# A change to a kernel

A Trainium2 kernel in Tile for eight cores. Each change is traced through the code before it is run; then its result is given, and at the end why.

## The reference

~~~python
import numpy as np
import jax
import jax.numpy as jnp
def _softmax(x, axis=-1):
    return jax.nn.softmax(x, axis=axis)
def _gelu(x):
    return jax.nn.gelu(x, approximate=True)
def _silu(x):
    return jax.nn.silu(x)
def _sigmoid(x):
    return jax.nn.sigmoid(x)
def _layernorm(x, axis=-1, eps=1e-5):
    m = jnp.mean(x, axis=axis, keepdims=True)
    v = jnp.var(x, axis=axis, keepdims=True)
    return (x - m) / jnp.sqrt(v + eps)
def _scatter_add(tgt, idx, src, axis=0):
    return tgt.at[idx].add(src)
def _segment_sum(src, seg, n):
    return jax.ops.segment_sum(src, seg, n)
kernel_name = 'mk_conv_seq_d1_conv_nchw1024_735131'
def setup_float32(seed: int = 0):
    np.random.seed(seed)
    _w = jnp.asarray
    def _rec_inputs():
        import jax
        import jax.numpy as jnp
        _gk = jax.random.key(0)
        x = -0.0003929 + 0.9999 * jax.random.normal(jax.random.fold_in(_gk, 1), (16, 1024, 32, 32), jnp.float32)
        return x
    x = _rec_inputs()
    def _L0_conv_setup():
        import jax, jax.numpy as jnp
        import numpy as np
        import math
        B, CIN, CP, H, W = (16, 1024, 512, 32, 32)
        ORDER = 2
        GAMMA = 0.0001
        EPS = 1e-05
        def _rbf_kernel(t, p, g):
            b, c, h, w = t.shape
            n = c * h * w
            tf = t.reshape(b, n)
            pf = p.reshape(b, n)
            gf = g.reshape(b, n)
            beta = math.exp(-2.0 * GAMMA)
            alphas = [math.sqrt((2.0 * GAMMA) ** o / math.factorial(o) * beta) for o in range(ORDER + 1)]
            t_taylor = jnp.stack([jnp.float32(a) * tf ** o for o, a in enumerate(alphas)], axis=1)
            p_taylor = jnp.stack([jnp.float32(a) * pf ** o for o, a in enumerate(alphas)], axis=1)
            att = jnp.einsum('bkn,bn->bk', p_taylor, gf)
            out = jnp.einsum('bk,bkn->bn', att, t_taylor)
            return out.reshape(b, c, h, w)
        key = jax.random.key(0)
        k = jax.random.split(key, 5)
        x = jax.random.normal(k[0], (B, CIN, H, W), dtype=jnp.float32)
        s_in = 1.0 / math.sqrt(CIN)
        s_p = 1.0 / math.sqrt(CP)
        Wt = jax.random.normal(k[1], (CP, CIN), dtype=jnp.float32) * s_in
        Wp = jax.random.normal(k[2], (CP, CIN), dtype=jnp.float32) * s_in
        Wg = jax.random.normal(k[3], (CP, CIN), dtype=jnp.float32) * s_in
        Wz = jax.random.normal(k[4], (CIN, CP), dtype=jnp.float32) * s_p
        gn_w = jnp.ones((CIN,), dtype=jnp.float32)
        gn_b = jnp.zeros((CIN,), dtype=jnp.float32)
        return {'x': x, 'Wt': Wt, 'Wp': Wp, 'Wg': Wg, 'Wz': Wz, 'gn_w': gn_w, 'gn_b': gn_b}
    _L0_conv_all = _L0_conv_setup()
    _L0_conv_in = {k: v for k, v in _L0_conv_all.items() if k in ('Wt', 'Wp', 'Wg', 'Wz', 'gn_w', 'gn_b', )}
    del _L0_conv_all
    return {
        "x": x,
        "L0_conv_Wt": _L0_conv_in["Wt"],
        "L0_conv_Wp": _L0_conv_in["Wp"],
        "L0_conv_Wg": _L0_conv_in["Wg"],
        "L0_conv_Wz": _L0_conv_in["Wz"],
        "L0_conv_gn_w": _L0_conv_in["gn_w"],
        "L0_conv_gn_b": _L0_conv_in["gn_b"],
    }
def reference_float32(x, L0_conv_Wt, L0_conv_Wp, L0_conv_Wg, L0_conv_Wz, L0_conv_gn_w, L0_conv_gn_b):
    import jax
    import jax.numpy as jnp
    def _L0_conv_ref(x, Wt, Wp, Wg, Wz, gn_w, gn_b):
        import jax, jax.numpy as jnp
        import numpy as np
        import math
        B, CIN, CP, H, W = (16, 1024, 512, 32, 32)
        ORDER = 2
        GAMMA = 0.0001
        EPS = 1e-05
        def _rbf_kernel(t, p, g):
            b, c, h, w = t.shape
            n = c * h * w
            tf = t.reshape(b, n)
            pf = p.reshape(b, n)
            gf = g.reshape(b, n)
            beta = math.exp(-2.0 * GAMMA)
            alphas = [math.sqrt((2.0 * GAMMA) ** o / math.factorial(o) * beta) for o in range(ORDER + 1)]
            t_taylor = jnp.stack([jnp.float32(a) * tf ** o for o, a in enumerate(alphas)], axis=1)
            p_taylor = jnp.stack([jnp.float32(a) * pf ** o for o, a in enumerate(alphas)], axis=1)
            att = jnp.einsum('bkn,bn->bk', p_taylor, gf)
            out = jnp.einsum('bk,bkn->bn', att, t_taylor)
            return out.reshape(b, c, h, w)
        t = jnp.einsum('oc,bchw->bohw', Wt, x)
        p = jnp.einsum('oc,bchw->bohw', Wp, x)
        g = jnp.einsum('oc,bchw->bohw', Wg, x)
        y = _rbf_kernel(t, p, g)
        z = jnp.einsum('oc,bchw->bohw', Wz, y)
        mu = jnp.mean(z, axis=(1, 2, 3), keepdims=True)
        var = jnp.mean((z - mu) ** 2, axis=(1, 2, 3), keepdims=True)
        zn = (z - mu) * jax.lax.rsqrt(var + EPS)
        zn = zn * gn_w[None, :, None, None] + gn_b[None, :, None, None]
        return zn + x
    def _gn(v, G=32, eps=1e-5):
        B_, C_, H_, W_ = v.shape
        g = v.reshape(B_, G, C_ // G, H_, W_)
        m = jnp.mean(g, axis=(2, 3, 4), keepdims=True)
        s = jnp.var(g, axis=(2, 3, 4), keepdims=True)
        return ((g - m) / jnp.sqrt(s + eps)).reshape(v.shape)
    def _ln_c(v, eps=1e-6):
        m = jnp.mean(v, axis=1, keepdims=True)
        s = jnp.var(v, axis=1, keepdims=True)
        return (v - m) / jnp.sqrt(s + eps)
    def _ln_t(v, eps=1e-5):
        m = jnp.mean(v, axis=-1, keepdims=True)
        s = jnp.var(v, axis=-1, keepdims=True)
        return (v - m) / jnp.sqrt(s + eps)
    def _to_tokens(v):
        B_, C_, H_, W_ = v.shape
        return v.reshape(B_, C_, H_ * W_).transpose(0, 2, 1)
    def _from_tokens(t, like):
        B_, C_, H_, W_ = like.shape
        return t.transpose(0, 2, 1).reshape(B_, C_, H_, W_)
    x = _L0_conv_ref(x, L0_conv_Wt, L0_conv_Wp, L0_conv_Wg, L0_conv_Wz, L0_conv_gn_w, L0_conv_gn_b)
    return x
_drawn_inputs = setup_float32
def setup_float32(seed=0):
    import zlib
    import numpy as np
    out = dict(_drawn_inputs(seed))
    spreads = {'L0_conv_gn_w': (1.0, 0.2), 'L0_conv_gn_b': (0.0, 0.1)}
    factors = {'L0_conv_Wt': 8.0, 'L0_conv_Wp': 8.0}
    for name, (base, spread) in spreads.items():
        noise = np.random.default_rng([zlib.crc32(name.encode()), seed]).standard_normal(out[name].shape)
        drawn = base * np.exp(spread * noise) if base else spread * noise
        out[name] = jnp.asarray(drawn.astype(out[name].dtype))
    for name, factor in factors.items():
        out[name] = (out[name] * factor).astype(out[name].dtype)
    return out
def setup_inputs():
    return {k: jnp.asarray(v).astype(jnp.bfloat16) for k, v in setup_float32(0).items()}
def reference(**inputs):
    out = reference_float32(**{k: v.astype(jnp.float32) for k, v in inputs.items()})
    return jax.tree.map(lambda v: v.astype(jnp.bfloat16), out)
~~~

## The kernel

This version passes the check below.

~~~python
import math
import numpy as np
import concourse.bass as bass
from concourse import mybir
from concourse.libnrt import PhysicalAddress, get_dma_mask_from_physical
from concourse.masks import make_identity
from concourse.replica_groups import logical_to_physical_core_id
BF = mybir.dt.bfloat16
F32 = mybir.dt.float32
ALU = mybir.AluOpType
ACTF = mybir.ActivationFunctionType
ET = mybir.EngineType
GAMMA = 0.0001
EPS = 1e-05
BETA = math.exp(-2.0 * GAMMA)
ALPHA2 = [((2.0 * GAMMA) ** o) / math.factorial(o) * BETA for o in range(3)]
NW = 8
PX = 256
KC = 8
IB = 4
JB = 8
NSLOT = 2
TOTAL = 1024.0 * 1024.0
ORDER = [(n, i) for h in (0, 2) for n in "pg" for i in (h, h + 1)] + [("t", i) for i in range(IB)]
def input_shard_spec():
    return {"x": ("core_a", None, ("core_b", "hbm"), None)}
def _route(arm):
    rank = arm.logical % 8
    parity = arm.pa.node_id & 1
    dst = logical_to_physical_core_id(arm.logical - rank, parity, trn_type="TRN2")
    mask = get_dma_mask_from_physical(arm.pa.phys, dst)
    return rank, PhysicalAddress.from_phys(dst), mask
def kernel(tc, ins, outs):
    nc = tc.nc
    x, out = ins["x"], outs[0]
    xv = x.rearrange("b (k p) h w -> b p k (h w)", p=128)
    ov = out.rearrange("b (j p) h w -> b p j (h w)", p=128)
    wp, wg, wt, wz = (ins["L0_conv_W" + c] for c in "pgtz")
    groups = [list(range(8))]
    tab = np.zeros((8, 8, 128), np.float32)
    for a in range(8):
        tab[a, (a // 4) * 4:(a // 4) * 4 + 4] = 1.0
    masks = nc.inline_tensor(tab, name="quad_masks")
    att_scale = np.array([[ALPHA2[0], ALPHA2[1], ALPHA2[2]] * 2], np.float32)
    z_scale = np.array([[128.0 / TOTAL, 128.0 / TOTAL, 1.0 / TOTAL]], np.float32)
    scales = nc.inline_tensor(np.concatenate([att_scale, z_scale], axis=1), name="stat_scales")
    from contextlib import ExitStack
    with ExitStack() as es:
        const = es.enter_context(tc.sbuf_pool(name="const", bufs=1))
        nat = es.enter_context(tc.sbuf_pool(name="nat", bufs=1))
        work = es.enter_context(tc.sbuf_pool(name="work", bufs=2))
        small = es.enter_context(tc.sbuf_pool(name="small", bufs=3))
        ps = es.enter_context(tc.psum_pool(name="ps", bufs=7))
        pss = es.enter_context(tc.psum_pool(name="pss", bufs=1))
        ident = const.tile([128, 128], BF, name="ident")
        warm = const.tile([128, 512], BF, name="warm")
        nc.vector.memset(warm[:], 0.0)
        make_identity(nc, ident[:])
        ones = const.tile([128, 1], F32, name="ones")
        nc.vector.memset(ones[:], 1.0)
        xs = [const.tile([128, KC, PX], BF, name=f"x{w}") for w in range(NW)]
        wT = {n: const.tile([128, IB, KC, 128], BF, name=f"wT_{n}") for n in "pgt"}
        wzT = const.tile([128, JB, IB, 128], BF, name="wzT")
        natw = {n: nat.tile([128, IB, 1024], BF, name=f"nat_{n}") for n in "pgt"}
        natz = nat.tile([128, JB, 512], BF, name="nat_z")
        gnw = const.tile([128, JB], BF, name="gnw")
        gnb = const.tile([128, JB], BF, name="gnb")
        mask = const.tile([8, 128], F32, name="mask")
        scl = const.tile([1, 9], F32, name="scl")
        rs = const.tile([128, JB], F32, name="rs")
        attg = [const.tile([8, 6], F32, name=f"attg{w}") for w in range(NW)]
        zg = [const.tile([8, 3], F32, name=f"zg{w}") for w in range(NW)]
        arow = [const.tile([1, 6], F32, name=f"arow{w}") for w in range(NW)]
        zrow = [const.tile([1, 3], F32, name=f"zrow{w}") for w in range(NW)]
        recv = [const.tile([128, 7, JB * PX], BF, name=f"recv{s}") for s in range(NSLOT)]
        srcs = {"p": wp, "g": wg, "t": wt}
        wview = {n: srcs[n].rearrange("(i p) c -> p i c", p=128) for n in srcs}
        nc.sync.dma_start(out=natw["p"][:, 0, :], in_=wview["p"][:, 0, :])
        nc.sync.dma_start(out=xs[0][:, 0:4], in_=xv[0, :, 0:4])
        nc.sync.dma_start(out=xs[0][:, 4:8], in_=xv[0, :, 4:8])
        for n, i in ORDER[1:]:
            nc.sync.dma_start(out=natw[n][:, i, :], in_=wview[n][:, i, :])
        nc.sync.dma_start(out=xs[1][:], in_=xv[1])
        zv = wz.rearrange("(j p) c -> p j c", p=128)
        nc.sync.dma_start(out=natz[:, 0:4], in_=zv[:, 0:4])
        nc.sync.dma_start(out=natz[:, 4:8], in_=zv[:, 4:8])
        pid = nc.sync.partition_id()
        nc.sync.dma_start(out=mask[:], in_=masks[bass.ds(pid, 1)].rearrange("a r f -> (a r) f"))
        nc.sync.dma_start(out=scl[:], in_=scales[:, :])
        with nc.allow_non_contiguous_dma(reason="1024 parameters"):
            nc.sync.dma_start(out=gnw[:], in_=ins["L0_conv_gn_w"].rearrange("(j p) -> p j", p=128))
            nc.sync.dma_start(out=gnb[:], in_=ins["L0_conv_gn_b"].rearrange("(j p) -> p j", p=128))
        for w in range(2, NW):
            nc.sync.dma_start(out=xs[w][:], in_=xv[w])
        shared = [t[:] for t in attg + zg + recv]
        cc = es.enter_context(tc.collective(replica_groups=groups, shared_outs=shared, sems=8 * NW + 1))
        att_sem, z_sem, credit_sem = (cc.sems[k * NW:(k + 1) * NW] for k in range(3))
        out_sem = {(w, h, d): cc.sems[3 * NW + 4 * w + 2 * h + d]
                   for w in range(NW) for h in range(2) for d in range(2)}
        own_sem = cc.sems[7 * NW]
        sent_sem = cc.sems[7 * NW + 1:8 * NW + 1]
        own = [0]
        es.enter_context(tc.manual_schedule(engines={ET.PE, ET.DVE, ET.Activation}))
        flip = [0]
        def evac(dst, src):
            flip[0] ^= 1
            if flip[0]:
                nc.vector.tensor_copy(dst, src)
            else:
                nc.scalar.copy(dst, src)
        def transpose_w(n, i):
            pt = ps.tile([128, KC, 128], BF, name="pt", tag="mm")
            for k in range(KC):
                nc.tensor.transpose(pt[:, k, :], natw[n][:, i, k * 128:(k + 1) * 128], ident[:])
            evac(wT[n][:, i], pt[:])
        def transpose_z(h):
            pt = ps.tile([128, 2, IB, 128], BF, name="pt", tag="mm")
            for jj in range(2):
                for i in range(IB):
                    nc.tensor.transpose(pt[:, jj, i, :], natz[:, 2 * h + jj, i * 128:(i + 1) * 128], ident[:])
            evac(wzT[:, 2 * h:2 * h + 2], pt[:])
        def row_sums(js):
            for j in js:
                junk = work.tile([128, 512], BF, name="junk")
                nc.scalar.activation(junk[:], natz[:, j, :], ACTF.Identity, accum_out=rs[:, j:j + 1])
        st = {}
        def proj_block(n, w, i):
            if i % 2 == 0:
                st[w][n] = ps.tile([128, 2, PX], F32, name="pp", tag="mm")
            pt = st[w][n]
            for k in range(KC):
                nc.tensor.matmul(pt[:, i % 2, :], lhsT=wT[n][:, i, k, :], rhs=xs[w][:, k, :],
                                 start=(k == 0), stop=(k == KC - 1))
        def pg_stats(w, h):
            a, pp, pg_ = st[w]["att"], st[w]["p"], st[w]["g"]
            gs = work.tile([128, 2, PX], F32, name="gs")
            nc.scalar.activation(gs[:], pg_[:], ACTF.Identity, accum_out=a[:, 3 * h:3 * h + 1])
            m = work.tile([128, 2, PX], F32, name="pgm")
            nc.vector.scalar_tensor_tensor(out=m[:], in0=pp[:], scalar=1.0, in1=gs[:], op0=ALU.mult,
                                           op1=ALU.mult, accum_out=a[:, 3 * h + 1:3 * h + 2])
            m2 = work.tile([128, 2, PX], BF, name="pgm2")
            nc.vector.scalar_tensor_tensor(out=m2[:], in0=pp[:], scalar=1.0, in1=m[:], op0=ALU.mult,
                                           op1=ALU.mult, accum_out=a[:, 3 * h + 2:3 * h + 3])
        def fold_send(stat, n, scale, gath, sem, row):
            pt = pss.tile([128, 16], F32, name="pst", tag="small")
            nc.tensor.matmul(pt[0:1, 0:n], lhsT=ones[:], rhs=stat[:], start=True, stop=True)
            nc.vector.tensor_tensor(out=row[:], in0=pt[0:1, 0:n], in1=scale, op=ALU.mult)
            inc = cc.remote_dma_broadcast_einops(gath[:], row[:], remote_sem=sem, repeat="R p f -> S (R p) f",
                                                 local_sem=own_sem)
            own[0] += nc.gpsimd.remote_dma_broadcast_local_sem_inc
            cc.wait_inc(sem, inc, acquire=[gath[:]])
        def att_fold(w):
            fold_send(st[w]["att"], 6, scl[:, 0:6], attg[w], att_sem[w], arow[w])
        def z_fold(w):
            fold_send(st[w]["zst"], 3, scl[:, 6:9], zg[w], z_sem[w], zrow[w])
        def att_recv(w):
            pt = pss.tile([128, 16], F32, name="pst", tag="small")
            nc.tensor.matmul(pt[:, 0:6], lhsT=mask[:], rhs=attg[w][:], start=True, stop=True)
            c = small.tile([128, 3], F32, name="coef")
            nc.vector.tensor_reduce(out=c[:], in_=pt[:, 0:6].rearrange("p (h c) -> p c h", h=2),
                                    op=ALU.add, axis=mybir.AxisListType.X)
            t = st[w]["tt"]
            u = work.tile([128, IB, PX], BF, name="u")
            y = work.tile([128, IB, PX], BF, name="y")
            for h in range(2):
                s = slice(2 * h, 2 * h + 2)
                nc.vector.tensor_scalar(out=u[:, s], in0=t[:, s], scalar1=c[:, 2:3], scalar2=c[:, 1:2],
                                        op0=ALU.mult, op1=ALU.add)
                nc.vector.tensor_tensor(out=y[:, s], in0=u[:, s], in1=t[:, s], op=ALU.mult)
            st[w]["y"], st[w]["c"] = y, c
        def z_block(w, j):
            if j == 0:
                st[w]["z"] = work.tile([128, JB, PX], BF, name="z")
                st[w]["zs"] = small.tile([128, JB, 6], F32, name="zs")
            if j % 2 == 0:
                st[w]["pz"] = ps.tile([128, 2, PX], F32, name="pz", tag="mm")
            y, z, zs, pt = (st[w][n] for n in ("y", "z", "zs", "pz"))
            for i in range(IB):
                nc.tensor.matmul(pt[:, j % 2, :], lhsT=wzT[:, j, i, :], rhs=y[:, i, :],
                                 start=(i == 0), stop=(i == IB - 1))
            if j % 2:
                for jj in (j - 1, j):
                    nc.vector.bn_stats(out=zs[:, jj, :], in_=pt[:, jj % 2, :])
                nc.scalar.copy(z[:, j - 1:j + 1], pt[:])
        def z_stats(w):
            zs = st[w]["zs"]
            b = st[w]["b"] = small.tile([128, JB], F32, name="bias")
            nc.vector.tensor_scalar(out=b[:], in0=rs[:], scalar1=st[w]["c"][:, 0:1], scalar2=None, op0=ALU.mult)
            zst = small.tile([128, 3], F32, name="zst")
            v = zs[:].rearrange("p j (h c) -> p j h c", c=3)
            mp = small.tile([128, JB, 2], F32, name="mp")
            nc.vector.scalar_tensor_tensor(out=mp[:], in0=v[:, :, :, 1], scalar=1.0,
                                           in1=b[:].unsqueeze(2).broadcast_to([128, JB, 2]),
                                           op0=ALU.mult, op1=ALU.add, accum_out=zst[:, 0:1])
            sq = small.tile([128, JB, 2], F32, name="sq")
            nc.vector.scalar_tensor_tensor(out=sq[:], in0=mp[:], scalar=1.0, in1=mp[:],
                                           op0=ALU.mult, op1=ALU.mult, accum_out=zst[:, 1:2])
            nc.vector.tensor_reduce(out=zst[:, 2:3], in_=v[:, :, :, 2], op=ALU.add, axis=mybir.AxisListType.XY)
            st[w]["zst"] = zst
        def z_recv(w):
            pt = pss.tile([128, 16], F32, name="pst", tag="small")
            nc.tensor.matmul(pt[:, 0:3], lhsT=mask[:], rhs=zg[w][:], start=True, stop=True)
            s = small.tile([128, 3], F32, name="zsum")
            nc.vector.tensor_copy(s[:], pt[:, 0:3])
            r = small.tile([128, 2], F32, name="rstd")
            nc.vector.scalar_tensor_tensor(out=r[:, 0:1], in0=s[:, 0:1], scalar=s[:, 0:1], in1=s[:, 1:2],
                                           op0=ALU.mult, op1=ALU.subtract)
            nc.vector.scalar_tensor_tensor(out=r[:, 0:1], in0=s[:, 2:3], scalar=EPS, in1=r[:, 0:1],
                                           op0=ALU.add, op1=ALU.subtract)
            nc.scalar.activation(r[:, 0:1], r[:, 0:1], ACTF.Sqrt)
            nc.vector.reciprocal(r[:, 1:2], r[:, 0:1])
            A = small.tile([128, JB], F32, name="A")
            nc.vector.tensor_scalar(out=A[:], in0=gnw[:], scalar1=r[:, 1:2], scalar2=None, op0=ALU.mult)
            B = small.tile([128, JB], F32, name="B")
            nc.vector.scalar_tensor_tensor(out=B[:], in0=st[w]["b"][:], scalar=s[:, 0:1], in1=A[:],
                                           op0=ALU.subtract, op1=ALU.mult)
            nc.vector.tensor_tensor(out=B[:], in0=B[:], in1=gnb[:], op=ALU.add)
            st[w]["A"], st[w]["B"] = A, B
            st[w]["o"] = work.tile([128, JB, PX], BF, name="o")
        def scale(w, j, on_act):
            z, A, B = st[w]["z"], st[w]["A"], st[w]["B"]
            if on_act:
                nc.scalar.activation(z[:, j], z[:, j], ACTF.Identity, bias=B[:, j:j + 1], scale=A[:, j:j + 1])
            else:
                nc.vector.tensor_scalar(out=z[:, j], in0=z[:, j], scalar1=A[:, j:j + 1], scalar2=B[:, j:j + 1],
                                        op0=ALU.mult, op1=ALU.add)
        def add_x(w, s_):
            nc.vector.tensor_tensor(out=st[w]["o"][:, s_], in0=st[w]["z"][:, s_], in1=xs[w][:, s_], op=ALU.add)
        def credit(w):
            if NSLOT <= w < NW:
                st.setdefault("credit", {})[w] = cc.remote_sem_update_broadcast(
                    credit_sem[w], release=[recv[w % NSLOT][:]], local_sem=own_sem)
                own[0] += st["credit"][w].ins.local_sem_inc()
        def ship(w, parts=((0, JB),)):
            slot, o = recv[w % NSLOT], st[w]["o"]
            of = o[:].rearrange("p j f -> p (j f)")
            if w >= NSLOT:
                cc.wait_inc(credit_sem[w], st["credit"][w].ins.remote_sem_inc(), block_collective=True)
            def sent(v, n):
                cc.wait_inc(sent_sem[v], n, acquire_for_writing=[st[v]["o"][:]], block_collective=True)
            for arm in tc.SwitchCoreId([ET.Pool, ET.SP], n=256):
                rank, pa, emask = _route(arm)
                if rank:
                    engines = bin(emask).count("1")
                    if w:
                        sent(w - 1, engines)
                    for h, (j0, j1) in enumerate(parts):
                        f = slice(j0 * PX, j1 * PX)
                        cc.remote_dma(slot[:, rank - 1, f], of[:, f], remote_sem=out_sem[w, h, rank // 4], pid=pa.pnc,
                                      routing_id=pa.rid, dma_engine_mask=emask, local_sem=sent_sem[w])
                    if w == NW - 1:
                        sent(w, engines * len(parts))
                    continue
                total = [0, 0]
                for r in range(1, 8):
                    src = logical_to_physical_core_id(arm.logical + r, arm.pa.node_id & 1, trn_type="TRN2")
                    total[r // 4] += bin(get_dma_mask_from_physical(src, arm.pa.phys)).count("1")
                def take(h, d):
                    j0, j1 = parts[h]
                    f = slice(j0 * PX, j1 * PX)
                    ranks = range(4 * d + (d == 0), 4 * d + 4)
                    cc.wait_inc(out_sem[w, h, d], total[d], acquire=[slot[:, ranks[0] - 1:ranks[-1], f]])
                    for r in ranks:
                        nc.sync.dma_start(out=ov[d * NW + w, :, j0:j1, (r % 4) * PX:(r % 4 + 1) * PX],
                                          in_=slot[:, r - 1, f].rearrange("p (j f) -> p j f", f=PX))
                for h, (j0, j1) in enumerate(parts):
                    nc.sync.dma_start(out=ov[w, :, j0:j1, 0:PX], in_=o[:, j0:j1])
                for h in range(len(parts)):
                    take(h, 0)
                for h in range(len(parts)):
                    take(h, 1)
        def run(hooks, k):
            for f, *args in hooks.get(k, ()):
                f(*args)
        def project(w, hooks, first=False):
            st[w] = {"att": small.tile([128, 6], F32, name="att")}
            pend = {}
            if first:
                for n, i in ORDER[:2]:
                    transpose_w(n, i)
            for idx, (n, i) in enumerate(ORDER):
                proj_block(n, w, i)
                if first and idx + 2 < len(ORDER):
                    transpose_w(*ORDER[idx + 2])
                if i % 2:
                    h = i // 2
                    pend[n, h] = st[w][n]
                    if n == "g":
                        st[w]["p"] = pend["p", h]
                        pg_stats(w, h)
                    elif n == "t":
                        if h == 0:
                            st[w]["tt"] = work.tile([128, IB, PX], BF, name="t", bufs=3)
                        nc.scalar.copy(st[w]["tt"][:, i - 1:i + 1], st[w][n][:])
                run(hooks, idx)
        def zphase(w):
            for j in range(JB):
                z_block(w, j)
            z_stats(w)
        def scales(w, js, every):
            for j in js:
                scale(w, j, j % every != 0)
        for _ in range(6):
            pt = ps.tile([128, 512], F32, name="pw", tag="mm")
            nc.tensor.matmul(pt[:], lhsT=warm[:, 0:128], rhs=warm[:], start=True, stop=True)
        L = slice(0, 4), slice(4, 8)
        project(0, {9: [(att_fold, 0)]}, first=True)
        for w in range(1, NW):
            hooks = {k: [] for k in range(12)}
            if w == 1:
                for h in range(4):
                    hooks[h].append((transpose_z, h))
                hooks[1].append((row_sums, range(0, 4)))
                hooks[3].append((row_sums, range(4, 8)))
            if w >= 2:
                hooks[2].append((add_x, w - 2, L[0]))
                hooks[3] += [(add_x, w - 2, L[1]), (ship, w - 2)]
            hooks[2].insert(0, (att_recv, w - 1))
            hooks[4].append((zphase, w - 1))
            hooks[6] += [(z_fold, w - 1), (credit, w - 1)]
            hooks[9].append((att_fold, w))
            hooks[11] += [(z_recv, w - 1), (scales, w - 1, range(JB), 4)]
            project(w, hooks)
        add_x(w - 1, L[0])
        add_x(w - 1, L[1])
        ship(w - 1)
        credit(w)
        att_recv(w)
        zphase(w)
        z_fold(w)
        z_recv(w)
        for h in range(2):
            scales(w, range(4 * h, 4 * h + 4), 2)
            add_x(w, L[h])
        ship(w, parts=((0, 4), (4, 8)))
        cc.wait_inc(own_sem, own[0], acquire_for_writing=[t[:] for t in arow + zrow], block_collective=True)
~~~

## The check

Each version is built for the chip and then run in the instruction-level simulator with its race detector on. The run must end, and the outputs must be finite and agree with the reference within bounds. A version can fail by a data race, a semaphore race, a deadlock, NaN or inf, wrong values, a read of memory that it has not written, or a refusal by the build. The simulator fills memory that was never written with NaN and refuses most reads of bytes that still belong to an earlier tile. Tile gives a tile its slot at its first write; tiles of one tag take their slots in the order in which the code first writes them, while other ready work may be reordered; a deadlock over slots is found when the kernel is built.

## Change 1, to the kernel above

~~~diff
--- before.py
+++ after.py
@@ -19,11 +19,20 @@
 KC = 8
 IB = 4
 JB = 8
-NSLOT = 2
+NSLOT = 3
 TOTAL = 1024.0 * 1024.0
+CLASSES = [(1,), (2, 4), (3, 5), (6,), (7,)]
+NCLS = len(CLASSES)
+FIRST = [(n, i) for n in "pgt" for i in range(IB)]
 ORDER = [(n, i) for h in (0, 2) for n in "pg" for i in (h, h + 1)] + [("t", i) for i in range(IB)]
 def input_shard_spec():
-    return {"x": ("core_a", None, ("core_b", "hbm"), None)}
+    chip = ("core_a", "core_b", "hbm")
+    return {
+        "x": ("core_a", None, ("core_b", "hbm"), None),
+        "L0_conv_Wg": (None, chip),
+        "L0_conv_Wt": (None, chip),
+        "L0_conv_Wz": (chip, None),
+    }
 def _route(arm):
     rank = arm.logical % 8
     parity = arm.pa.node_id & 1
@@ -59,31 +68,34 @@
         ones = const.tile([128, 1], F32, name="ones")
         nc.vector.memset(ones[:], 1.0)
         xs = [const.tile([128, KC, PX], BF, name=f"x{w}") for w in range(NW)]
-        wT = {n: const.tile([128, IB, KC, 128], BF, name=f"wT_{n}") for n in "pgt"}
-        wzT = const.tile([128, JB, IB, 128], BF, name="wzT")
-        natw = {n: nat.tile([128, IB, 1024], BF, name=f"nat_{n}") for n in "pgt"}
-        natz = nat.tile([128, JB, 512], BF, name="nat_z")
+        wTp = const.tile([128, IB, KC, 128], BF, name="wTp")
+        wTx = {n: const.tile([128, KC, 512], BF, name=f"wT_{n}") for n in "gt"}
+        wzx = const.tile([128, JB, 516], BF, name="wzT")
+        natp = nat.tile([128, IB, 1024], BF, name="nat_p")
+        natx = {n: nat.tile([128, IB, 128], BF, name=f"nat_{n}") for n in "gtz"}
+        part = {n: nat.tile([128, 516 if n == "z" else 512], BF, name=f"part_{n}") for n in "gtz"}
+        nc.vector.memset(part["z"][:, 512:516], 0.0)
         gnw = const.tile([128, JB], BF, name="gnw")
         gnb = const.tile([128, JB], BF, name="gnb")
         mask = const.tile([8, 128], F32, name="mask")
         scl = const.tile([1, 9], F32, name="scl")
-        rs = const.tile([128, JB], F32, name="rs")
+        rs = wzx[:, :, 512:514].bitcast(F32).rearrange("p j f -> p (j f)")
         attg = [const.tile([8, 6], F32, name=f"attg{w}") for w in range(NW)]
         zg = [const.tile([8, 3], F32, name=f"zg{w}") for w in range(NW)]
         arow = [const.tile([1, 6], F32, name=f"arow{w}") for w in range(NW)]
         zrow = [const.tile([1, 3], F32, name=f"zrow{w}") for w in range(NW)]
         recv = [const.tile([128, 7, JB * PX], BF, name=f"recv{s}") for s in range(NSLOT)]
-        srcs = {"p": wp, "g": wg, "t": wt}
-        wview = {n: srcs[n].rearrange("(i p) c -> p i c", p=128) for n in srcs}
-        nc.sync.dma_start(out=natw["p"][:, 0, :], in_=wview["p"][:, 0, :])
+        pview = wp.rearrange("(i p) c -> p i c", p=128)
+        nc.sync.dma_start(out=natp[:, 0, :], in_=pview[:, 0, :])
+        nc.sync.dma_start(out=natx["g"][:], in_=wg.rearrange("(i p) c -> p i c", p=128))
         nc.sync.dma_start(out=xs[0][:, 0:4], in_=xv[0, :, 0:4])
         nc.sync.dma_start(out=xs[0][:, 4:8], in_=xv[0, :, 4:8])
-        for n, i in ORDER[1:]:
-            nc.sync.dma_start(out=natw[n][:, i, :], in_=wview[n][:, i, :])
+        nc.sync.dma_start(out=natp[:, 1, :], in_=pview[:, 1, :])
+        nc.sync.dma_start(out=natx["t"][:], in_=wt.rearrange("(i p) c -> p i c", p=128))
+        nc.sync.dma_start(out=natx["z"][:], in_=wz.rearrange("p (i c) -> p i c", c=128))
+        for i in (2, 3):
+            nc.sync.dma_start(out=natp[:, i, :], in_=pview[:, i, :])
         nc.sync.dma_start(out=xs[1][:], in_=xv[1])
-        zv = wz.rearrange("(j p) c -> p j c", p=128)
-        nc.sync.dma_start(out=natz[:, 0:4], in_=zv[:, 0:4])
-        nc.sync.dma_start(out=natz[:, 4:8], in_=zv[:, 4:8])
         pid = nc.sync.partition_id()
         nc.sync.dma_start(out=mask[:], in_=masks[bass.ds(pid, 1)].rearrange("a r f -> (a r) f"))
         nc.sync.dma_start(out=scl[:], in_=scales[:, :])
@@ -92,13 +104,14 @@
             nc.sync.dma_start(out=gnb[:], in_=ins["L0_conv_gn_b"].rearrange("(j p) -> p j", p=128))
         for w in range(2, NW):
             nc.sync.dma_start(out=xs[w][:], in_=xv[w])
-        shared = [t[:] for t in attg + zg + recv]
-        cc = es.enter_context(tc.collective(replica_groups=groups, shared_outs=shared, sems=8 * NW + 1))
-        att_sem, z_sem, credit_sem = (cc.sems[k * NW:(k + 1) * NW] for k in range(3))
-        out_sem = {(w, h, d): cc.sems[3 * NW + 4 * w + 2 * h + d]
-                   for w in range(NW) for h in range(2) for d in range(2)}
-        own_sem = cc.sems[7 * NW]
-        sent_sem = cc.sems[7 * NW + 1:8 * NW + 1]
+        shared = [t[:] for t in attg + zg + recv + [wTx["g"], wTx["t"], wzx]]
+        nsem = 3 * NW + 1 + NW + 3 + NCLS * (NW + 1)
+        cc = es.enter_context(tc.collective(replica_groups=groups, shared_outs=shared, sems=nsem))
+        pool = iter(cc.sems)
+        att_sem, z_sem, credit_sem, sent_sem = ([next(pool) for _ in range(NW)] for _ in range(4))
+        own_sem = next(pool)
+        gather_sem = {n: next(pool) for n in "gtz"}
+        out_sem = {(w, h, c): next(pool) for w in range(NW) for h in range(1 + (w == NW - 1)) for c in range(NCLS)}
         own = [0]
         es.enter_context(tc.manual_schedule(engines={ET.PE, ET.DVE, ET.Activation}))
         flip = [0]
@@ -108,28 +121,33 @@
                 nc.vector.tensor_copy(dst, src)
             else:
                 nc.scalar.copy(dst, src)
-        def transpose_w(n, i):
+        def transpose_p(i):
             pt = ps.tile([128, KC, 128], BF, name="pt", tag="mm")
             for k in range(KC):
-                nc.tensor.transpose(pt[:, k, :], natw[n][:, i, k * 128:(k + 1) * 128], ident[:])
-            evac(wT[n][:, i], pt[:])
-        def transpose_z(h):
-            pt = ps.tile([128, 2, IB, 128], BF, name="pt", tag="mm")
-            for jj in range(2):
-                for i in range(IB):
-                    nc.tensor.transpose(pt[:, jj, i, :], natz[:, 2 * h + jj, i * 128:(i + 1) * 128], ident[:])
-            evac(wzT[:, 2 * h:2 * h + 2], pt[:])
-        def row_sums(js):
-            for j in js:
-                junk = work.tile([128, 512], BF, name="junk")
-                nc.scalar.activation(junk[:], natz[:, j, :], ACTF.Identity, accum_out=rs[:, j:j + 1])
+                nc.tensor.transpose(pt[:, k, :], natp[:, i, k * 128:(k + 1) * 128], ident[:])
+            nc.vector.tensor_copy(wTp[:, i], pt[:])
+        def gather(n, dst):
+            pt = ps.tile([128, IB, 128], BF, name="pt", tag="mm")
+            for i in range(IB):
+                nc.tensor.transpose(pt[:, i, :], natx[n][:, i, :], ident[:])
+            nc.scalar.copy(part[n][:, 0:512], pt[:].rearrange("p i c -> p (i c)"))
+            inc = cc.remote_dma_broadcast_einops(dst[:], part[n][:], remote_sem=gather_sem[n],
+                                                 repeat="R p f -> S p R f", local_sem=own_sem)
+            own[0] += nc.gpsimd.remote_dma_broadcast_local_sem_inc
+            cc.wait_inc(gather_sem[n], inc, acquire=[dst[:]])
+        def row_sums():
+            junk = work.tile([128, 512], BF, name="junk", bufs=1)
+            nc.scalar.activation(junk[:], natx["z"][:].rearrange("p i c -> p (i c)"), ACTF.Identity,
+                                 accum_out=part["z"][:, 512:514].bitcast(F32))
+        def wT(n, i, k):
+            return wTp[:, i, k, :] if n == "p" else wTx[n][:, k, i * 128:(i + 1) * 128]
         st = {}
         def proj_block(n, w, i):
             if i % 2 == 0:
                 st[w][n] = ps.tile([128, 2, PX], F32, name="pp", tag="mm")
             pt = st[w][n]
             for k in range(KC):
-                nc.tensor.matmul(pt[:, i % 2, :], lhsT=wT[n][:, i, k, :], rhs=xs[w][:, k, :],
+                nc.tensor.matmul(pt[:, i % 2, :], lhsT=wT(n, i, k), rhs=xs[w][:, k, :],
                                  start=(k == 0), stop=(k == KC - 1))
         def pg_stats(w, h):
             a, pp, pg_ = st[w]["att"], st[w]["p"], st[w]["g"]
@@ -138,7 +156,7 @@
             m = work.tile([128, 2, PX], F32, name="pgm")
             nc.vector.scalar_tensor_tensor(out=m[:], in0=pp[:], scalar=1.0, in1=gs[:], op0=ALU.mult,
                                            op1=ALU.mult, accum_out=a[:, 3 * h + 1:3 * h + 2])
-            m2 = work.tile([128, 2, PX], BF, name="pgm2")
+            m2 = work.tile([128, 2, PX], BF, name="pgm2", bufs=1)
             nc.vector.scalar_tensor_tensor(out=m2[:], in0=pp[:], scalar=1.0, in1=m[:], op0=ALU.mult,
                                            op1=ALU.mult, accum_out=a[:, 3 * h + 2:3 * h + 3])
         def fold_send(stat, n, scale, gath, sem, row):
@@ -167,7 +185,9 @@
                 nc.vector.tensor_scalar(out=u[:, s], in0=t[:, s], scalar1=c[:, 2:3], scalar2=c[:, 1:2],
                                         op0=ALU.mult, op1=ALU.add)
                 nc.vector.tensor_tensor(out=y[:, s], in0=u[:, s], in1=t[:, s], op=ALU.mult)
-            st[w]["y"], st[w]["c"] = y, c
+            b = small.tile([128, JB], F32, name="bias")
+            nc.vector.tensor_scalar(out=b[:], in0=rs, scalar1=c[:, 0:1], scalar2=None, op0=ALU.mult)
+            st[w]["y"], st[w]["b"] = y, b
         def z_block(w, j):
             if j == 0:
                 st[w]["z"] = work.tile([128, JB, PX], BF, name="z")
@@ -176,7 +196,7 @@
                 st[w]["pz"] = ps.tile([128, 2, PX], F32, name="pz", tag="mm")
             y, z, zs, pt = (st[w][n] for n in ("y", "z", "zs", "pz"))
             for i in range(IB):
-                nc.tensor.matmul(pt[:, j % 2, :], lhsT=wzT[:, j, i, :], rhs=y[:, i, :],
+                nc.tensor.matmul(pt[:, j % 2, :], lhsT=wzx[:, j, i * 128:(i + 1) * 128], rhs=y[:, i, :],
                                  start=(i == 0), stop=(i == IB - 1))
             if j % 2:
                 for jj in (j - 1, j):
@@ -184,8 +204,7 @@
                 nc.scalar.copy(z[:, j - 1:j + 1], pt[:])
         def z_stats(w):
             zs = st[w]["zs"]
-            b = st[w]["b"] = small.tile([128, JB], F32, name="bias")
-            nc.vector.tensor_scalar(out=b[:], in0=rs[:], scalar1=st[w]["c"][:, 0:1], scalar2=None, op0=ALU.mult)
+            b = st[w]["b"]
             zst = small.tile([128, 3], F32, name="zst")
             v = zs[:].rearrange("p j (h c) -> p j h c", c=3)
             mp = small.tile([128, JB, 2], F32, name="mp")
@@ -208,13 +227,14 @@
             nc.vector.scalar_tensor_tensor(out=r[:, 0:1], in0=s[:, 2:3], scalar=EPS, in1=r[:, 0:1],
                                            op0=ALU.add, op1=ALU.subtract)
             nc.scalar.activation(r[:, 0:1], r[:, 0:1], ACTF.Sqrt)
+            B = small.tile([128, JB], F32, name="B")
+            nc.vector.scalar_tensor_tensor(out=B[:], in0=st[w]["b"][:], scalar=s[:, 0:1], in1=gnw[:],
+                                           op0=ALU.subtract, op1=ALU.mult)
             nc.vector.reciprocal(r[:, 1:2], r[:, 0:1])
             A = small.tile([128, JB], F32, name="A")
             nc.vector.tensor_scalar(out=A[:], in0=gnw[:], scalar1=r[:, 1:2], scalar2=None, op0=ALU.mult)
-            B = small.tile([128, JB], F32, name="B")
-            nc.vector.scalar_tensor_tensor(out=B[:], in0=st[w]["b"][:], scalar=s[:, 0:1], in1=A[:],
-                                           op0=ALU.subtract, op1=ALU.mult)
-            nc.vector.tensor_tensor(out=B[:], in0=B[:], in1=gnb[:], op=ALU.add)
+            nc.vector.scalar_tensor_tensor(out=B[:], in0=B[:], scalar=r[:, 1:2], in1=gnb[:],
+                                           op0=ALU.mult, op1=ALU.add)
             st[w]["A"], st[w]["B"] = A, B
             st[w]["o"] = work.tile([128, JB, PX], BF, name="o")
         def scale(w, j, on_act):
@@ -233,6 +253,7 @@
                 own[0] += st["credit"][w].ins.local_sem_inc()
         def ship(w, parts=((0, JB),)):
             slot, o = recv[w % NSLOT], st[w]["o"]
+            cls = {r: c for c, ranks in enumerate(CLASSES) for r in ranks}
             of = o[:].rearrange("p j f -> p (j f)")
             if w >= NSLOT:
                 cc.wait_inc(credit_sem[w], st["credit"][w].ins.remote_sem_inc(), block_collective=True)
@@ -246,42 +267,39 @@
                         sent(w - 1, engines)
                     for h, (j0, j1) in enumerate(parts):
                         f = slice(j0 * PX, j1 * PX)
-                        cc.remote_dma(slot[:, rank - 1, f], of[:, f], remote_sem=out_sem[w, h, rank // 4], pid=pa.pnc,
+                        cc.remote_dma(slot[:, rank - 1, f], of[:, f], remote_sem=out_sem[w, h, cls[rank]], pid=pa.pnc,
                                       routing_id=pa.rid, dma_engine_mask=emask, local_sem=sent_sem[w])
                     if w == NW - 1:
                         sent(w, engines * len(parts))
                     continue
-                total = [0, 0]
+                engines = {}
                 for r in range(1, 8):
                     src = logical_to_physical_core_id(arm.logical + r, arm.pa.node_id & 1, trn_type="TRN2")
-                    total[r // 4] += bin(get_dma_mask_from_physical(src, arm.pa.phys)).count("1")
-                def take(h, d):
+                    engines[r] = bin(get_dma_mask_from_physical(src, arm.pa.phys)).count("1")
+                def take(h, c):
                     j0, j1 = parts[h]
                     f = slice(j0 * PX, j1 * PX)
-                    ranks = range(4 * d + (d == 0), 4 * d + 4)
-                    cc.wait_inc(out_sem[w, h, d], total[d], acquire=[slot[:, ranks[0] - 1:ranks[-1], f]])
+                    ranks = CLASSES[c]
+                    cc.wait_inc(out_sem[w, h, c], sum(engines[r] for r in ranks),
+                                acquire=[slot[:, r - 1, f] for r in ranks])
                     for r in ranks:
-                        nc.sync.dma_start(out=ov[d * NW + w, :, j0:j1, (r % 4) * PX:(r % 4 + 1) * PX],
+                        nc.sync.dma_start(out=ov[(r // 4) * NW + w, :, j0:j1, (r % 4) * PX:(r % 4 + 1) * PX],
                                           in_=slot[:, r - 1, f].rearrange("p (j f) -> p j f", f=PX))
                 for h, (j0, j1) in enumerate(parts):
                     nc.sync.dma_start(out=ov[w, :, j0:j1, 0:PX], in_=o[:, j0:j1])
-                for h in range(len(parts)):
                     take(h, 0)
                 for h in range(len(parts)):
-                    take(h, 1)
+                    for c in range(1, NCLS):
+                        take(h, c)
         def run(hooks, k):
             for f, *args in hooks.get(k, ()):
                 f(*args)
         def project(w, hooks, first=False):
             st[w] = {"att": small.tile([128, 6], F32, name="att")}
             pend = {}
-            if first:
-                for n, i in ORDER[:2]:
-                    transpose_w(n, i)
-            for idx, (n, i) in enumerate(ORDER):
+            order = FIRST if first else ORDER
+            for idx, (n, i) in enumerate(order):
                 proj_block(n, w, i)
-                if first and idx + 2 < len(ORDER):
-                    transpose_w(*ORDER[idx + 2])
                 if i % 2:
                     h = i // 2
                     pend[n, h] = st[w][n]
@@ -300,32 +318,32 @@
         def scales(w, js, every):
             for j in js:
                 scale(w, j, j % every != 0)
-        for _ in range(6):
-            pt = ps.tile([128, 512], F32, name="pw", tag="mm")
-            nc.tensor.matmul(pt[:], lhsT=warm[:, 0:128], rhs=warm[:], start=True, stop=True)
+        def keep_warm(n):
+            for _ in range(n):
+                pt = ps.tile([128, 512], F32, name="pw", tag="mm")
+                nc.tensor.matmul(pt[:], lhsT=warm[:, 0:128], rhs=warm[:], start=True, stop=True)
+        keep_warm(6)
         L = slice(0, 4), slice(4, 8)
-        project(0, {9: [(att_fold, 0)]}, first=True)
+        transpose_p(0)
+        gather("g", wTx["g"])
+        project(0, {0: [(transpose_p, 1), (gather, "t", wTx["t"]), (row_sums,), (gather, "z", wzx)],
+                    1: [(transpose_p, 2), (transpose_p, 3)], 9: [(att_fold, 0)]}, first=True)
         for w in range(1, NW):
             hooks = {k: [] for k in range(12)}
-            if w == 1:
-                for h in range(4):
-                    hooks[h].append((transpose_z, h))
-                hooks[1].append((row_sums, range(0, 4)))
-                hooks[3].append((row_sums, range(4, 8)))
             if w >= 2:
                 hooks[2].append((add_x, w - 2, L[0]))
                 hooks[3] += [(add_x, w - 2, L[1]), (ship, w - 2)]
             hooks[2].insert(0, (att_recv, w - 1))
             hooks[4].append((zphase, w - 1))
-            hooks[6] += [(z_fold, w - 1), (credit, w - 1)]
+            hooks[6] += [(z_fold, w - 1), (credit, w)]
             hooks[9].append((att_fold, w))
             hooks[11] += [(z_recv, w - 1), (scales, w - 1, range(JB), 4)]
             project(w, hooks)
+        keep_warm(6)
+        att_recv(w)
         add_x(w - 1, L[0])
         add_x(w - 1, L[1])
         ship(w - 1)
-        credit(w)
-        att_recv(w)
         zphase(w)
         z_fold(w)
         z_recv(w)
@@ -333,4 +351,4 @@
             scales(w, range(4 * h, 4 * h + 4), 2)
             add_x(w, L[h])
         ship(w, parts=((0, 4), (4, 8)))
-        cc.wait_inc(own_sem, own[0], acquire_for_writing=[t[:] for t in arow + zrow], block_collective=True)
+        cc.wait_inc(own_sem, own[0], acquire_for_writing=[t[:] for t in arow + zrow + list(part.values())], block_collective=True)
~~~

### Trace

1. The hunks in order.
 - `NSLOT` goes from 2 to 3, which gives a third `recv` tile. `CLASSES` and `FIRST` are new, and Wg, Wt and Wz become eight-way shards.
 - Tiles: `wTp`, `wTx`, `wzx` of 516 columns, `natp`, `natx` and `part` replace the old weights. `rs` becomes an fp32 view of `wzx`. The loads change with them.
 - Semaphores: an iterator deals out `nsem` of them, and `gather_sem` is new.
 - `transpose_p`, `gather` and the function `wT` are new, and `row_sums` is rewritten. `junk` and `pgm2` get `bufs=1`.
 - `bias` moves to `att_recv`, and `B` in `z_recv` is rewritten.
 - `ship` waits by class. `project` uses `FIRST`. The hooks change, `credit(w)` moves, and the tail gains `keep_warm(6)` and an earlier `att_recv(w)`.

2. SBUF, bytes per partition.
 - Weights and inputs: `xs` 8×4096 = 32768, `wTp` 8192, `wTx` 16384, `wzx` 8×516×2 = 8256, `natp` 8192, `natx` 3072, `part` 1024+1024+1032 = 3080, together 79944.
 - `recv` is 3×7×2048×2 = 86016, giving 165960.
 - `ident` 256, `warm` 1024, `mask` 512 and five tiny tiles at 32 or less come to about 1950. The 32 stat tiles at 32 each add 1024, giving about 168940.
 - `work`: `junk` 1024, `gs` 4096, `pgm` 4096, `pgm2` 1024, `u` 4096, `y` 4096, `z` 8192, `o` 8192, `t` 6144 = 40960, giving about 209900.
 - `small`, with each tile rounded up to 32, is 576×3 = 1728, giving about 211620.
 The Trainium skill's SBUF page leaves about 208 KiB = 212992, so roughly 1.3 KiB remains. The two `bufs=1` edits save 2048, without which it would not fit. It fits by this sum, though any unseen reservation of that size would break it.

3. Are the gathered weights in the right layout? `natx["g"]` is [row, i, c], with c the core's 128 columns. The transpose gives `pt[c, i, row]`, and `part[c, i*128+row]` lands in `wTx[c, R, ...]`. `wT` reads `wTx[n][:, k, i*128:(i+1)*128]`: contraction chunk k = R and output block i. For z, shard R holds rows R·128 onward. `part["z"][c, i*128+row]` lands in `wzx[c, j, ...]`, and `lhsT=wzx[:, j, i*128:(i+1)*128]` agrees. The shard order (core_a, core_b, hbm) is the one that `ov` already implies with `r // 4` and `r % 4`. The layout holds.

4. Is every byte of `part["z"]` written before it is sent? Columns 0:512 come from the scalar copy, 512:514 from the `accum_out` of `row_sums`, and 514:516 from the memset of `512:516`. The hook at index 0 lists `row_sums` before `gather "z"`. The fp32 view starts at byte 1024 of a 1032-byte row, both multiples of 4. `row_sums` puts the sum of row p on partition p, and `rs[p, j]` reads it as row j·128+p, as before. Merging `p j f` with f = 1 leaves eight elements at step 258, a legal free-dim step. No NaN source here.

5. Can a reader of `wTx` or `wzx` run ahead of the remote writes? `gather` ends with `cc.wait_inc(gather_sem[n], inc, acquire=[dst[:]])`, in the same form as `fold_send`. First readers: `proj_block("g")` at index 4 and `proj_block("t")` at index 8 of `FIRST`, and `att_recv(0)` (through `rs`) and `zphase(0)` in trip w=1. All follow their gather in program order. The destinations are in `shared` and are never rewritten, so no credit is needed.

6. Can the gathers block each other across cores? On each core the g gather needs its own load, four transposes and a copy, and no other gather. The t and z gathers come at index 0, before PE reaches any g block. Even if one queue waited for g before sending t, every core would have sent g already. No cycle. `part` is sent once, and the last line waits for `own[0]`, to which each gather added its increment, with `part` in the acquired list.

7. Semaphore count. Four lists of 8 make 32, plus own 1 and gather 3. The `out_sem` entries are 7×5 + 10 = 45, so the total is 81. `nsem` = 24+1+8+3+5×9 = 81. Equal.

8. Class waits. Class (2,4) has two senders on one semaphore, and the wait asks for `sum(engines[r] for r in ranks)`, which needs both complete. Each (w, h, c) has its own semaphore and is waited for once. The acquired slices are slot indices r−1, the ones that are then read. For w=7 two parts use h=0 and 1, both of which exist. For w<7 only h=0 is used.

9. Slots of `recv`. First reuse: w=3, slot 0, previous user ship(0), issued at trip 2 hook 3; `credit(3)` follows at trip 3 hook 6. Middle: `credit(5)` releases slot 2 after ship(2) at trip 4. Last: `credit(7)` releases slot 1 after ship(4) at trip 6. The release names the whole `recv` tile, so it follows the output DMAs' reads. ship(3) at trip 5 finds `st["credit"][3]`, and ship(7) in the tail finds entry 7. No credit depends on a later ship, so no circular wait forms.

10. PSUM. `mm` has 7 banks and `pss` has 1, together 8. In the first trip p h0, p h1 and g h0 may be held together, with transpose tiles passing through; each transpose is copied out by DVE or ACT without waiting for PE work later in order. Under `FIRST`, `pend["p", h]` exists when each g pair ends, and index 7 (g3) completes the stats before `att_fold` at 9. The tail's `keep_warm(6)` follows t copies and readers issued earlier, so slots come free.

11. Moved `bias`: `b` is written in `att_recv(w)` and last read in `z_recv(w)` in the same trip, with 3 buffers. New `B`: (b − mean)·gnw, then ·rstd + gnb, algebraically the old value; `r[:, 1:2]` is written by the reciprocal in front of it. Tile supplies the waits between these DVE instructions. In the tail, `att_recv(7)` precedes `add_x(6)`. It waits for every core's `att_fold(7)`, issued earlier, and `o` reuse is still covered by `sent(w - 1)`.

12. Weighing. No access was found that nothing orders, no count disagrees, and no wait lacks its increment. The riskiest new access is the read of `wTx` and `wzx`, closed by `cc.wait_inc(gather_sem[n], inc, acquire=[dst[:]])`. What remains is the thin SBUF margin and the builder's handling of the bitcast view. The forecast is a pass, with a build refusal as the main alternative.

Verdict before the run: it passes the check (chance of passing: 80 in 100).

### Result

The version produced NaN or inf.

~~~text
concourse.bass_interp.WorkerFailure: Worker process crashed during simulation: 5 (exit code 1), 6 (exit code 1), 8 (exit code 1)
Worker 5 raised bass_rust.NonfiniteError: part_z_139 has 1 nan elements, 0.0015140503875968993%
(The other workers' errors are in this exception's `raised`, and on stderr.)
~~~

## Trying a fix

Worker 5's line names `part_z_139`. The tile `part["z"]` has 128·516 = 66048 elements, and 1/66048 is the printed 0.00151 percent, so one element was NaN in a read of the whole tile as bf16. The broadcast in `gather` is likely that read. Columns 512:514 hold an fp32 row sum, written through `.bitcast(F32)`. Its low half is free mantissa bits. They form a bf16 NaN when eight exponent bits are ones and the rest is not zero, near 1 in 256 over 128 rows. Change 1 set this off by packing `rs` into the weights. As long as it is sent as bf16, the column needs numbers that are finite as bf16 and keep the precision. Sending the rounded sum and its remainder does that, and the receiver adds them; the receiving view `rs` goes too.

~~~diff
--- before.py
+++ after.py
@@ -80,5 +80,5 @@
         mask = const.tile([8, 128], F32, name="mask")
         scl = const.tile([1, 9], F32, name="scl")
-        rs = wzx[:, :, 512:514].bitcast(F32).rearrange("p j f -> p (j f)")
+        rsum = const.tile([128, 1], F32, name="rsum")
         attg = [const.tile([8, 6], F32, name=f"attg{w}") for w in range(NW)]
         zg = [const.tile([8, 3], F32, name=f"zg{w}") for w in range(NW)]
@@ -139,5 +139,8 @@
             junk = work.tile([128, 512], BF, name="junk", bufs=1)
             nc.scalar.activation(junk[:], natx["z"][:].rearrange("p i c -> p (i c)"), ACTF.Identity,
-                                 accum_out=part["z"][:, 512:514].bitcast(F32))
+                                 accum_out=rsum[:])
+            nc.vector.tensor_copy(part["z"][:, 512:513], rsum[:])
+            nc.vector.tensor_tensor(out=part["z"][:, 513:514], in0=rsum[:], in1=part["z"][:, 512:513],
+                                    op=ALU.subtract)
         def wT(n, i, k):
             return wTp[:, i, k, :] if n == "p" else wTx[n][:, k, i * 128:(i + 1) * 128]
@@ -187,5 +190,6 @@
                 nc.vector.tensor_tensor(out=y[:, s], in0=u[:, s], in1=t[:, s], op=ALU.mult)
             b = small.tile([128, JB], F32, name="bias")
-            nc.vector.tensor_scalar(out=b[:], in0=rs, scalar1=c[:, 0:1], scalar2=None, op0=ALU.mult)
+            nc.vector.tensor_tensor(out=b[:], in0=wzx[:, :, 512], in1=wzx[:, :, 513], op=ALU.add)
+            nc.vector.tensor_scalar(out=b[:], in0=b[:], scalar1=c[:, 0:1], scalar2=None, op0=ALU.mult)
             st[w]["y"], st[w]["b"] = y, b
         def z_block(w, j):
~~~

Every element of `part["z"]` is now a finite bf16 number, and the two halves restore the sum to about 2^-17 of its size. `rsum` costs 32 bytes per partition against roughly 1.3 KiB left. The two new DVE writes wait only for `row_sums` on local data and precede the z gather in program order, so no cycle forms. What remains is a second fault, such as a race in the gathers, that the early stop hid. Chance of passing: 84 in 100.

The patched version passed the check.

The run confirms that a rounded sum and its remainder pass. It was not run on a chip. The patch cures the fault: no stored half is a NaN. It gives up the exact fp32 sum, and the add repeats in every `att_recv`; doing it once after the z gather was untried. The forecast's "wait only for `row_sums`" is false: both DVE writes also follow the memset of `512:516`, and the subtraction reads the copy's result.

## Why change 1 failed

The type under which bytes are read decides whether they are finite. The low half of a finite fp32 number has no exponent of its own, so read as bf16 it can hold any pattern. This follows from the two formats and from `part[n][:]`, a bf16 view of a `BF` tile; the runs do not tell whether the checker goes by the tile or the view. Before the change `rs` was an `F32` tile of its own and was never sent.

The Trainium skill's DMA page makes copy a memcpy, with a cast where dtypes differ; here both sides are bf16. On a chip the bytes of the failing version would arrive intact, and only the checker objects.

The trace in hindsight. Step 4 went wrong. It checked that every byte of `part["z"]` was written and that the fp32 view was aligned, then closed with "No NaN source here." Reading each half of the fp32 pattern by the tile's own type would have shown that a NaN was possible. Step 12 named "the builder's handling of the bitcast view" but forecast a pass and saw in the view only the risk of a build refusal.

Step 2 miscounts slightly: with `rs` now a view, the tiny tiles besides the stat tiles are four (`ones`, `gnw`, `gnb`, `scl`), not five, and `scl` is 36 bytes, above the stated 32. The total stays about 1.3 KiB under the limit, and the patched version's `rsum` fitted as well.

To carry over. When a change packs fp32 values into a bf16 tile through a bitcast, check the tile's own type and every access that sees those bytes as bf16: the low half of a finite fp32 can read as NaN, which this checker rejects although no instruction here computes with those bytes as bf16.
